# A change to a kernel

A Trainium2 kernel in raw Bass. Each change is traced through the code before it is run; then its result is given, and at the end why.

## The inputs

From the reference program:

~~~python
kernel_name = 'mk_adaln_d2_jaxref_r8_079e14'
~~~

The reference program's inputs, by name, type and shape:

~~~text
L0_attn_x: float32 [16, 512, 128]
L0_attn_A: float32 [128, 16, 16]
L0_attn_Bp: float32 [128, 16]
L0_attn_Cp: float32 [128, 16]
L0_attn_Dp: float32 [128]
L0_attn_Wg: float32 [128, 128]
L0_attn_bg: float32 [128]
L0_attn_gamma: float32 [128]
L0_attn_beta: float32 [128]
L0_ffn_gate_w: float32 [128, 8]
L0_ffn_gate_b: float32 [8]
L0_ffn_expert_w: float32 [8, 128, 128]
L0_ffn_expert_b: float32 [8, 128]
L0_c: float32 [16, 128]
L0_wmod: float32 [128, 768]
L1_attn_Wq: float32 [128, 128]
L1_attn_bq: float32 [128]
L1_attn_Wk: float32 [128, 128]
L1_attn_bk: float32 [128]
L1_attn_Wv: float32 [128, 128]
L1_attn_bv: float32 [128]
L1_attn_Wo: float32 [128, 128]
L1_attn_bo: float32 [128]
L1_ffn_norm_scale: float32 [128]
L1_ffn_gate_w: float32 [128, 8]
L1_ffn_gate_b: float32 [8]
L1_ffn_mlp1_w: float32 [8, 128, 512]
L1_ffn_mlp1_b: float32 [8, 512]
L1_ffn_mlp2_w: float32 [8, 256, 128]
L1_ffn_mlp2_b: float32 [8, 128]
L1_c: float32 [16, 128]
L1_wmod: float32 [128, 768]
~~~

## The kernel

This version passes the check below. Parts that the changes do not touch are left out, as marked.

~~~python
from contextlib import ExitStack
import concourse.bass as bass
from concourse import mybir
from concourse.alu_op_type import AluOpType as ALU
F32 = mybir.dt.float32
BF16 = mybir.dt.bfloat16
I32 = mybir.dt.int32
U32 = mybir.dt.uint32
ACT = mybir.ActivationFunctionType
AX = mybir.AxisListType
P = 128
D = 128
C = 4
# ... lines 14 to 17 left out
HD = D // H
# ... lines 19 to 29 left out
def build(nc, a, out):
    B = a["x"].shape[0]
    NI = B // U
    TILES = B * C
# ... lines 34 to 37 left out
    with ctx:
# ... lines 39 to 43 left out
        def sem(name):
            phase_sems.append(nc.alloc_semaphore(name=name))
# ... lines 46 to 56 left out
        ps = ctx.enter_context(nc.psum_tensor("ps", [P, 8, 512], F32))
# ... lines 58 to 74 left out
        with ExitStack() as sc:
# ... lines 76 to 79 left out
            GQ = G // FOURS
# ... lines 81 to 382 left out
                    def modulated(b):
                        act.wait_ge(s_nt, b + 1)
                        if b >= U:
                            act.wait_ge(s_xr, b - U + 1)
                        nc.scalar.activation(h_t[b % U][:, :], ps[:, TURN + b % 2, :], ACT.Identity,
                                             bias=mod_t[:, SA0, b:b + 1], scale=mod_t[:, CA0, b:b + 1]).then_inc(s_h, 1)
# ... lines 389 to 452 left out
                    def back(b):
                        pe.wait_ge(s_xr, b + 1)
                        if b >= 2:
                            pe.wait_ge(s_w, b - 1)
                        for c in range(C):
                            last = nc.tensor.transpose(ps[:, BACK1 + b % 2, c * P:(c + 1) * P], nrm[b % NB][:, c, :], ident)
                        last.then_inc(s_xt, 1)
# ... lines 460 to 531 left out
                def done(self, name, v):
                    if self.exists(v):
                        self.eng.wait_ge(s2[name], self.value(U, v + 1))
# ... lines 535 to 637 left out
        with ExitStack() as sc:
# ... lines 639 to 664 left out
            moments = sb("moments", [P, 6 * C, 2], scope=sc)
            equal = sb("equal", [P, C, E], scope=sc)
            largest = sb("largest", [P, C], scope=sc)
# ... lines 668 to 685 left out
            def done(eng, name, w):
                if exists(w):
                    eng.wait_ge(s[name], w + 1)
# ... lines 689 to 695 left out
            with nc.Block() as block:
# ... lines 697 to 717 left out
                    def spread(w):
                        expert(sp, "masked", w - W, E - 1)
                        landed(sp, s_kept, w)
                        sp.dma_start(wide[w % W][:, :, :], hot_dram[w % W].partition_broadcast(P)).then_inc(s_wide[w % W], 16)
# ... lines 722 to 785 left out
                def _(act):
# ... lines 787 to 804 left out
                    def norm_x(w):
                        if exists(w):
                            done(act, "x_shift", w)
                            done(act, "turned", w - 2)
                            for c in range(C):
                                t = w * C + c
                                last = nc.scalar.activation(xn[w % 2][:, c, :], x_tok[:, t, :], ACT.Identity, bias=shift_x[:, t:t + 1],
                                                            scale=rs_x[:, t:t + 1])
                            last.then_inc(s["normed"], 1)
                    def feat(w):
                        if exists(w):
                            done(act, "turned", w)
                            expert(act, "masked", w - W, E - 1)
                            nc.scalar.activation(f_t[w % W][:, :], ps[:, TURN, :], ACT.Identity, bias=mod_t[:, SB0, w:w + 1],
                                                 scale=mod_t[:, CB0, w:w + 1]).then_inc(s["feat"], 1)
# ... lines 820 to 850 left out
                def _(dve):
# ... lines 852 to 896 left out
                    def added(w):
                        if exists(w):
                            done(dve, "moe_ps", w)
                            nc.vector.tensor_tensor(tiles(x_tok, w), tiles(x_tok, w), ps[:, BACK, :].rearrange("p (c d) -> p c d", c=C), ALU.add).then_inc(s["added"], 1)
# ... lines 901 to 953 left out
                def _(pe):
                    def turn(w):
                        if exists(w):
                            done(pe, "feat", w - 1)
                            done(pe, "normed", w)
                            for c in range(C):
                                last = nc.tensor.transpose(ps[:, TURN, c * P:(c + 1) * P], xn[w % 2][:, c, :], ident)
                            last.then_inc(s["turned"], 1)
                    def logits(w):
                        if exists(w):
                            done(pe, "lg", w - 1)
                            done(pe, "feat", w)
                            for c in range(C):
                                last = nc.tensor.matmul(ps[:, LOGIT, c * E:(c + 1) * E], f_t[w % W][:, c * P:(c + 1) * P], gw0[:, :], start=True, stop=True)
                            last.then_inc(s["lg_ps"], 1)
# ... lines 969 to 1023 left out
        S = 2
        SP = S * P
# ... lines 1026 to 1030 left out
        V = 8
        GT = 4
        AW = 10
        FT = 32
        YW = 16
        assert 2 * C * P * AW - E * (SP - 1) > (FT - 1) * SP
        BT = -(-(2 * TILES // S + E - 1) // V) * V
# ... lines 1038 to 1060 left out
        with ExitStack() as sc:
# ... lines 1062 to 1064 left out
            lg_t = sb("lg_t", [P, P], scope=sc)
# ... lines 1066 to 1068 left out
            ns = sb("ns", [P, 1], scope=sc)
# ... lines 1070 to 1080 left out
            KB = 3
# ... lines 1082 to 1093 left out
            lg = sb("lg", [P, 2, C * P], scope=sc)
            v1 = [sb(f"v1{j}", [P, C, VE, H], scope=sc) for j in range(2)]
            kvb = sb("kvb", [P, KB * HD * D], scope=sc)
            kv = [kvb[:, j * HD * D:(j + 1) * HD * D].rearrange("p (e d) -> p e d", d=D) for j in range(KB)]
            qc = [sb(f"qc{j}", [P, HD, P], scope=sc) for j in range(2)]
# ... lines 1099 to 1123 left out
            rank = sb("rank", [P, C, E], scope=sc)
# ... lines 1125 to 1136 left out
            XT, YB, HB = V * S * PAY, YW * S * D, C * D
# ... lines 1138 to 1146 left out
            WO, SPREAD, PAY_TURN, RANK = 6, 6, 6, 6
# ... lines 1148 to 1150 left out
            w2 = sb("w2", [P, E * 2 * D], scope=sc)
# ... lines 1152 to 1155 left out
            x_t = [qd[:, v * SP:(v + 1) * SP] for v in range(2)]
            WC = 4
            w1c = [(ex, lg)[j // 2][:, j % 2, :] for j in range(WC)]
            b1 = sb("b1", [P, E * NF], scope=sc)
            limit = sb("limit", [P, 1], scope=sc)
            s_w1 = [sem(f"p4_weights{j}") for j in range(WC)]
            glu = [qk[0][:, v, :].rearrange("p (f t) -> p f t", f=2) for v in range(2)]
            lin = [qk[1][:, v, :].rearrange("p (f t) -> p f t", f=2) for v in range(2)]
            gs = [nrm0[v][:, :, :].rearrange("p c d -> p (c d)").rearrange("p (f t) -> p f t", f=2) for v in range(2)]
            act_t = [f_t[v][:, :].rearrange("p (f t) -> p f t", f=2) for v in range(2)]
            yw = [room[:, XT + v * S * D:XT + (v + 1) * S * D].rearrange("p (c d) -> p c d", c=S) for v in range(YW)]
# ... lines 1167 to 1176 stand in the diff
            gates = payb[:, 0:B * D].rearrange("p (b d) -> p b d", d=D)
            s_gate = sem("p5_gates")
            s_sum = sem("p5_sum")
# ... lines 1180 to 1182 left out
            moe_names = ("weights", "x_ps", "x_t", "hg_ps", "h_ps", "glu", "lin", "gs", "a",
                     "y_ps", "yw", "second", "own", "dest", "split", "bias")
            m = {nm: sem(f"p4_{nm}") for nm in moe_names}
            s_in = [sem(f"p4_rows{v}") for v in range(V)]
            s_out = [sem(f"p4_out{v}") for v in range(YW)]
            def done(eng, name, v):
                if 0 <= v < BT:
                    eng.wait_ge(m[name], v + 1)
            def grouped(eng, name, v, per=1, k=1):
                if 0 <= v < BT:
                    eng.wait_ge(m[name], per * (v // GT) + k)
            def rows_in(eng, v):
                eng.wait_ge(s_in[v % V], 16 * (v // V + 1))
            def rows_out(eng, v):
                if 0 <= v < BT:
                    eng.wait_ge(s_out[v % YW], 16 * S * (v // YW + 1))
            def pack_of(eng, v):
                return eng.value_load(packs[0:1, v // V:v // V + 1], min_val=0, max_val=E ** V - 1)
            def expert_of(eng, packed, v):
                return eng.snap((packed >> (3 * (v % V))) & (E - 1), min_val=0, max_val=E - 1)
            seen = {}
            def need(eng, name, count):
                if count > seen.get((eng, name), 0):
                    eng.wait_ge(s[name], count)
                    seen[eng, name] = count
# ... lines 1208 to 1219 left out
            with nc.Block() as block:
                @block.sync
                def _(sp):
# ... lines 1223 to 1245 left out
                    sp.dma_start(number[:, :], a["numbers"][0:BT].partition_broadcast(P)).then_inc(s["experts"], 16)
                    sp.dma_start(w2[:, :], a["w2"].rearrange("p e k d -> p (e k d)")).then_inc(m["weights"], 16)
# ... lines 1248 to 1260 left out
                    def pads():
                        sp.wait_ge(s["place"], 2)
                        sp.wait_ge(s["padrow"], 2)
                        for e in range(E):
                            row = sp.value_load(counts[0:1, e:e + 1], min_val=e * CAP, max_val=(e + 1) * CAP - SP)
                            sp.dma_start(rows_of[bass.ds(row, SP), :].rearrange("(p c) d -> p c d", c=S), far[:, :, :]).then_inc(s["pads"], 16)
                    def second_part():
                        sp.wait_ge(s["pads"], 16 * E)
                        for j in range(PB):
                            sp.wait_ge(s_scat[j], 16 * SCATTERS * (B // PB))
# ... lines 1271 to 1280 stand in the diff
                        done(sp, "x_ps", v - V)
                        grouped(sp, "dest", v - V)
                        sp.dma_start(xt[:, v % V, :, :], rows_of[bass.ds(at, SP), :].rearrange("(p c) d -> p c d", c=S)).then_inc(s_in[v % V], 16)
                        e = expert_of(sp, packed, v)
                        done(sp, "h_ps", v - WC)
                        sp.dma_start(w1c[v % WC], a["w1"][:, bass.ds(e, 1), :].rearrange("p e i -> p (e i)")).then_inc(s_w1[v % WC], 16)
                        if v == FT:
# ... lines 1288 to 1291 left out
                    for j in range(WC):
                        sp.wait_ge(s_w1[j], 16 * (BT // WC))
# ... lines 1294 to 1304 left out
                def _(pool):
# ... lines 1306 to 1323 left out
                    def send(w, i):
                        if exists(w):
# ... lines 1326 to 1328 left out
                            need(pool, "extra", w + 1)
                            t, slot = i // 2, i % 2
# ... lines 1331 to 1337 stand in the diff
                        send(n - 5, 0)
                        products(n, 1)
                        send(n - 5, 1)
                        send(n - 5, 2)
                        products(n, 2)
                        send(n - 5, 3)
# ... lines 1344 to 1351 stand in the diff
                            need(pool, "mv", w + 1)
                            need(pool, "sh", w - 1)
                            need(pool, "normed", w - 1)
# ... lines 1355 to 1357 left out
                    def square_root(w):
                        if exists(w):
                            need(pool, "sq", w + 1)
                            need(pool, "pay", w - 1)
                            nc.gpsimd.tensor_scalar(rm[w % 2][:, :], ms[w % 2][:, :], EPS, None, ALU.add).then_inc(s["me"], 1)
                            need(pool, "me", w + 1)
                            nc.gpsimd.tensor_tensor(rm[w % 2][:, :], rm[w % 2][:, :], k("minus_half")[:, 0:C], ALU.pow).then_inc(s["rm"], 1)
                    def place_rows(v):
                        done(pool, "yw", v)
                        for c in range(S):
                            nc.gpsimd.indirect_dma_start(parts, bass.IndirectOffsetOnAxis(ap=dest[:, v % YW, c:c + 1], axis=0),
                                                         yw[v % YW][:, c, :], None).then_inc(s_out[v % YW], 16)
# ... lines 1370 to 1388 stand in the diff
                        pool.wait_ge(s_scat[j], 16 * SCATTERS * (B // PB))
                    for v in range(BT - YW, BT):
                        rows_out(pool, v)
                @block.scalar
                def _(act):
# ... lines 1394 to 1403 left out
                    def variance_root(w):
                        if exists(w):
                            need(act, "lv", w + 1)
                            nc.scalar.activation(rv[w % 2][:, :], rv[w % 2][:, :], ACT.Exp, scale=-0.5).then_inc(s["rs"], 1)
                    def square_log(w):
                        if exists(w):
                            need(act, "sq", w + 1)
                            need(act, "pay", w - 1)
                            nc.scalar.activation(rm[w % 2][:, :], ms[w % 2][:, :], ACT.Ln, bias=eps[:, :], scale=1.0 / D).then_inc(s["me"], 1)
                    def square_root(w):
                        if exists(w):
                            need(act, "me", w + 1)
                            nc.scalar.activation(rm[w % 2][:, :], rm[w % 2][:, :], ACT.Exp, scale=-0.5).then_inc(s["rm"], 1)
                    def payload(w):
                        if exists(w):
# ... lines 1419 to 1423 left out
                            nc.scalar.activation(pay[w % PB][:, :, D:D + 1], place[:, :].unsqueeze(2), ACT.Copy, bias=float(2 * C * P * w)).then_inc(s["pay"], 1)
# ... lines 1425 to 1474 left out
                    def spread(w):
                        if exists(w):
                            need(act, "spread_ps", w + 1)
                            need(act, "att", w)
                            nc.scalar.activation(rb[:, :], ps[:, SPREAD, :], ACT.Copy).then_inc(s["spread"], 1)
                    def projected(w):
                        if exists(w):
                            need(act, "folded", 1)
                            need(act, "wo", w + 1)
                            need(act, "wo_ps", w)
                            nc.scalar.activation(wom[:, :], ps[:, WO, :], ACT.Identity, bias=mod_t[:, GA_BO, w:w + 1],
                                                 scale=mod_t[:, GA1, w:w + 1]).then_inc(s["wo_t"], 1)
                    def weigh(w):
                        if exists(w):
# ... lines 1489 to 1493 left out
                            nc.scalar.activation(pay[w % PB][:, :, D + 1:D + 2], idf[:, 1, :].unsqueeze(2), ACT.Copy).then_inc(s["labels"], 1)
                            need(act, "ee", w + 1)
                            nc.scalar.activation(wts[:, 2, :], wts[:, 1, :], ACT.Copy, bias=1.0).then_inc(s["e1"], 1)
                    def weigh_late(w):
                        if exists(w):
# ... lines 1499 to 1501 left out
                            nc.scalar.activation(pay[w % PB][:, :, D + 1:D + 2], idf[:, 1, :].unsqueeze(2), ACT.Copy).then_inc(s["labels"], 1)
                            nc.scalar.activation(wts[:, 1, :], wts[:, 0, :], ACT.Tanh, scale=0.5).then_inc(s["ee"], 1)
                            need(act, "ee", w + 1)
                            nc.scalar.activation(pay[w % PB][:, :, D + 3:D + 4], wts[:, 1, :].unsqueeze(2), ACT.Copy)
                            nc.scalar.activation(pay[w % PB][:, :, D + 2:D + 3], wts[:, 1, :].unsqueeze(2), ACT.Copy, scale=-0.5, bias=0.5).then_inc(s["extra"], 1)
                    def logarithm(w):
                        if exists(w):
                            need(act, "cor", w + 1)
                            nc.scalar.activation(lg[:, :, :], lg[:, :, :], ACT.Ln).then_inc(s["ln"], 1)
                    def squares(w):
                        if exists(w):
                            need(act, "h4", w + 1)
# ... lines 1514 to 1520 stand in the diff
                            last.then_inc(s["sq"], 1)
                    def feat(w):
                        if exists(w):
                            need(act, "turned", w + 1)
# ... lines 1525 to 1527 left out
                            nc.scalar.activation(f_t[w % 2][:, :], ps[:, X_TURN, :], ACT.Identity, bias=mod_t[:, SA1, w:w + 1],
                                                 scale=mod_t[:, CA1, w:w + 1]).then_inc(s["feat"], 1)
                    def normed(w):
                        if exists(w):
# ... lines 1532 to 1537 left out
                            last.then_inc(s["normed"], 1)
                    def logits_kept(w):
                        if exists(w):
                            need(act, "lg_ps", w + 1)
                            need(act, "lg_back", w)
                            nc.scalar.activation(lg_t[:, :], ps[:, LOGIT, 0:P], ACT.Copy).then_inc(s["lg_t"], 1)
                    def turned_pay(w):
                        if exists(w):
                            need(act, "pay_ps", w + 1)
# ... lines 1547 to 1553 stand in the diff
                        relu_keys(n - 3)
                        values(n - 3)
                        variance_log(n - 6)
                        variance_root(n - 6)
                        logits_kept(n - 8)
                        squares(n - 7)
# ... lines 1560 to 1565 left out
                        spread(n - 4)
                        payload(n - 7)
                        turned_pay(n - 7)
                        norm0(n)
# ... lines 1570 to 1577 stand in the diff
                    need(act, "turned", B)
                    def drain(v):
                        r, at = divmod(v, ROUND)
# ... lines 1581 to 1629 stand in the diff
                        act.dma_start(out[b].rearrange("(c p) d -> p c d", p=P), x_tok[:, b * C:(b + 1) * C, :]).then_inc(s_done, 16)
                    act.wait_ge(s_done, 16 * B)
                @block.vector
                def _(dve):
# ... lines 1634 to 1668 left out
                    nc.vector.tensor_copy(earlier[:, :], k("before"))
# ... lines 1670 to 1681 left out
                    def divided(w):
                        if exists(w):
                            need(dve, "red", C * (w + 1))
                            need(dve, "spread", w + 1)
                            need(dve, "wo", w)
                            nc.vector.tensor_tensor(g_t[:, :], ps[:, NUM, :], rb[:, :], ALU.mult).then_inc(s["att"], 1)
                    def weighted(w, c):
# ... lines 1689 to 1694 left out
                            nc.vector.tensor_tensor(qc[g % 2][:, :, :], cum(g), q_in, ALU.mult).then_inc(s["qc"], 1)
                    def denominators(w):
                        if exists(w):
                            need(dve, "den", w + 1)
                            need(dve, "spread_ps", w)
                            nc.vector.reciprocal(rden[0:DP, :], ps[0:DP, DEN, 0:P]).then_inc(s["rden"], 1)
# ... lines 1701 to 1727 left out
                            nc.vector.tensor_tensor(skv[w % 2][:, :, :, :], state_ps(), mask, ALU.mult).then_inc(s["ds"], 1)
# ... lines 1729 to 1734 left out
                    def residual(w):
                        if exists(w):
                            need(dve, "wo_ps", w + 1)
                            nc.vector.tensor_tensor(seq(w), seq(w), ps[:, BACK, :].rearrange("p (c d) -> p c d", c=C), ALU.add).then_inc(s["x3"], 1)
                    def moments(w):
# ... lines 1740 to 1750 left out
                    def shifted(w):
                        if exists(w):
                            need(dve, "rs", w + 1)
                            need(dve, "normed", w - 1)
                            nc.vector.scalar_tensor_tensor(sh[w % 2][:, :], mv[w % 2][:, :, 0], -1.0, rv[w % 2][:, :], ALU.mult, ALU.mult).then_inc(s["sh"], 1)
                    def modulated(w):
                        if exists(w):
                            dve.wait_ge(s_rows[w % W], 16 * (w // W) + 16)
                            need(dve, "normed", w + 1)
                            nc.vector.tensor_tensor(h_of(w)[:, :, :], h_of(w)[:, :, :], rows[w % W][:, 0:1, :].to_broadcast([P, C, D]), ALU.mult).then_inc(s["cb"], 1)
                            need(dve, "cb", w + 1)
                            nc.vector.tensor_tensor(h_of(w)[:, :, :], h_of(w)[:, :, :], rows[w % W][:, 1:2, :].to_broadcast([P, C, D]), ALU.add).then_inc(s["h4"], 1)
# ... lines 1763 to 1767 left out
                    def added(w):
                        if exists(w):
                            need(dve, "gx", w + 1)
                            nc.vector.tensor_tensor(seq(w), seq(w), gx[w % 2][:, :, :], ALU.add).then_inc(s["x4"], 1)
                    def logits(w):
                        if exists(w):
                            need(dve, "lg_back", w + 1)
                            need(dve, "idx", w)
                            nc.vector.tensor_tensor(logit[:, :, :], ps[:, LOGIT, 0:P].rearrange("p (t e) -> p t e", t=C)[:, :, 0:E],
                                                    gb[:, :, :].to_broadcast([P, C, E]), ALU.add).then_inc(s["lg"], 1)
                    def largest(w):
                        if exists(w):
                            need(dve, "lg", w + 1)
                            for t in range(C):
                                last = nc.vector.max(top[:, t, :], logit[:, t, :])
                            last.then_inc(s["max"], 1)
                    def chosen(w):
# ... lines 1785 to 1809 left out
                    def ranked(w):
                        if exists(w):
# ... lines 1812 to 1815 left out
                            nc.vector.tensor_tensor(rank[:, :, :], ps[:, RANK, 0:C * E].rearrange("p (e t) -> p t e", e=E),
                                                    slot0[:, :].unsqueeze(1).to_broadcast([P, C, E]), ALU.add).then_inc(s["rank"], 1)
                    def placed(w):
                        if exists(w):
                            need(dve, "rank", w + 1)
# ... lines 1821 to 1833 stand in the diff
                            if w >= 2:
                                dve.wait_ge(s_scat[(w - 2) % PB], 16 * SCATTERS * ((w - 2) // PB + 1))
                            nc.vector.tensor_copy(posu[w % 2][:, :, :], pos[:, :, :]).then_inc(s["posu"], 1)
                    def numbers():
# ... lines 1838 to 1844 left out
                        nc.vector.tensor_scalar(beside[:, :, 0], number[:, :], float(SP), float(2 * TILES * P), ALU.mult, ALU.add).then_inc(s["beside"], 1)
# ... lines 1846 to 1854 left out
                    def tiles_of_experts(second):
# ... lines 1856 to 1878 left out
                    def experts_of_tiles(second):
# ... lines 1880 to 1890 left out
                    def rows_of_tiles(second):
# ... lines 1892 to 1895 left out
                        nc.vector.tensor_tensor(digits[:, pk, :], ex_.rearrange("p (i v) -> p i v", v=V),
                                                k("powers").unsqueeze(1).to_broadcast([P, n // V, V]), ALU.mult)
                        link(nc.vector.tensor_scalar(ro, ro, float(SP), None, ALU.mult))
                        link(nc.vector.scalar_tensor_tensor(ro, ex_, float(CAP), ro, ALU.mult, ALU.add))
# ... lines 1900 to 1914 stand in the diff
                        corrected(n)
# ... lines 1916 to 1923 stand in the diff
                        shifted(n - 3)
                        gated(n - 4)
                        weighted(n - 1, 3)
                        moments(n - 2)
                        first_cum(n)
                        if n == 4:
                            numbers()
                        added(n - 5)
# ... lines 1932 to 1953 stand in the diff
                            experts_of_tiles(True)
# ... lines 1955 to 1965 stand in the diff
                    need(dve, "k_ps", B)
                    need(dve, "v_ps", B)
                    need(dve, "q_ps", B)
                    def weights_and_places(v):
                        at, gi, tiles = slice(v % YW, v % YW + GT), slice(v % V, v % V + GT), slice(v, v + GT)
# ... lines 1971 to 1974 left out
                        nc.vector.tensor_tensor(own[:, 0, at, :], xt[:, gi, :, D + 1], of_tile, ALU.is_equal).then_inc(m["second"], 1)
                        grouped(dve, "second", v)
                        nc.vector.tensor_scalar(own[:, 1, at, :], own[:, 0, at, :], 1.0, None, ALU.mult)
                        nc.vector.tensor_tensor(own[:, 3, at, :], own[:, 0, at, :], xt[:, gi, :, D + 3], ALU.mult).then_inc(m["own"], 1)
                        grouped(dve, "own", v, 4, 1)
                        nc.vector.tensor_tensor(own[:, 1, at, :], own[:, 1, at, :], xt[:, gi, :, D], ALU.add).then_inc(m["own"], 1)
                        done(dve, "yw", v + GT - 1 - YW)
                        nc.vector.tensor_tensor(own[:, 2, at, :], own[:, 3, at, :], xt[:, gi, :, D + 2], ALU.add)
                        grouped(dve, "own", v, 4, 2)
                        nc.vector.tensor_tensor(own[:, 1, at, :], own[:, 1, at, :], surplus[:, tiles].unsqueeze(2).to_broadcast([P, GT, S]), ALU.max).then_inc(m["own"], 1)
                        grouped(dve, "own", v, 4, 3)
                        nc.vector.tensor_tensor(own[:, 1, at, :], own[:, 1, at, :], beside[:, tiles, :], ALU.min).then_inc(m["own"], 1)
# ... lines 1987 to 2014 stand in the diff
                        drain(v)
                    def summed(b):
# ... lines 2017 to 2031 left out
                def _(pe):
# ... lines 2033 to 2078 left out
                    def sums(w, c):
# ... lines 2080 to 2086 left out
                    def reduced(w, c):
# ... lines 2088 to 2102 left out
                    def turned(w):
# ... lines 2104 to 2114 left out
                    def denominators(w):
# ... lines 2116 to 2134 left out
                    def spread(w):
# ... lines 2136 to 2147 left out
                    def projected(w):
# ... lines 2149 to 2158 left out
                    def back(w):
# ... lines 2160 to 2170 left out
                    def turn_pay(w):
# ... lines 2172 to 2215 left out
                    def ranks(w):
                        if exists(w):
# ... lines 2218 to 2227 left out
                            to = ps[:, RANK, 0:C * E].rearrange("p (e t) -> p e t", e=E)
# ... lines 2229 to 2233 left out
                    def logits(w):
# ... lines 2235 to 2248 left out
                    def logits_back(w):
                        if exists(w):
                            need(pe, "v", issued["values"])
                            need(pe, "x3", issued["back"])
                            need(pe, "qd", issued["first_cum"])
                            need(pe, "lg_t", issued["logits"])
                            need(pe, "lg", issued["logits_back"])
# ... lines 2256 to 2262 stand in the diff
                        reduced(n - 2, 0)
                        reduced(n - 2, 1)
                        back(n - 3)
                        spread(n - 2)
                        states(n - 1)
                        ranks(n - 6)
# ... lines 2269 to 2272 left out
                        reduced(n - 2, 2)
                        reduced(n - 2, 3)
                        keys(n)
                        sums(n - 1, 0)
                        denominators(n - 1)
                        values(n)
# ... lines 2279 to 2284 stand in the diff
                    need(pe, "rden", B)
# ... lines 2286 to 2291 stand in the diff
                            last.then_inc(m["x_ps"], 1)
                    def drain(v):
# ... lines 2294 to 2341 stand in the diff
                            pe.wait_ge(s["place"], 3 if v >= FT else 1)
                            ahead = pack_of(pe, v)
def constants():
    import numpy as np
    q = np.arange(P)
    parts = dict(
        ident=np.eye(P),
        upto=q[:, None] <= q[None],
        before=q[:, None] < q[None],
# ... lines 2351 to 2359 left out
def layouts(i):
# ... lines 2361 to 2366 left out
    return dict(
# ... lines 2368 to 2378 left out
        ns=i["L1_ffn_norm_scale"], gw1=i["L1_ffn_gate_w"], gb1=i["L1_ffn_gate_b"],
        w1=np.concatenate([w1[:, :, 0::2], w1[:, :, 1::2]], 2).transpose(1, 0, 2),
        b1=np.concatenate([b1[:, 0::2], b1[:, 1::2]], 1),
        w2=i["L1_ffn_mlp2_w"].reshape(E, 2, P, D).transpose(2, 0, 1, 3), b2=i["L1_ffn_mlp2_b"])
# ... lines 2383 to 2396 left out
~~~

## The check

Each version is built for the chip and then run in the instruction-level simulator with its race detector on. The run must end, and the outputs must be finite and agree with the reference within bounds. A version can fail by a data race, a semaphore race, a deadlock, NaN or inf, wrong values, a read of memory that it has not written, or a refusal by the build. The simulator fills memory that was never written with NaN and refuses most reads of bytes that still belong to an earlier tile. The race detector takes semaphore waits and drains, with what follows from them, as order. Queue order serves between TensorE's matmuls and transposes, except in the row-tile case below; on another engine it does not order a compute instruction's write after an earlier compute instruction's read, whatever the distance. It also counts as data races, when nothing orders them, two engines on one PSUM bank and 32-partition quadrant, reads included; two matmuls from different row tiles of one tiling mode into one bank and quadrant; and two Pool instructions in which different Q7 cores both read or both write the same 16 partitions, the cores being counted from each operand's start partition. A wait on an engine's compute instruction covers its earlier compute instructions. Most reads of SBUF or PSUM bytes last written under another tensor's name are refused, padding included.

## Change 1, to the kernel above

~~~diff
--- before.py
+++ after.py
@@ -1167,10 +1167,20 @@
             own = sb("own", [P, 4, YW, S], scope=sc)
             dest = sb("dest", [P, YW, S], U32, scope=sc)
             ROUND = 5
-            ROUNDS = 4
-            PADS = 4
-            PLAN = 18
+            ROUNDS = 5
+            PLAN = 23
             X_PS, Y_PS, H_PS = 0, 1, 2
+            WIDE = 30
+            spare = [kvb[:, j * C * P:(j + 1) * C * P].rearrange("p (f t) -> p f t", f=2) for j in range(4)]
+            for ring, more in zip((glu, lin, gs, act_t), spare):
+                ring.append(more)
+            x_t.append(kvb[:, 4 * C * P:4 * C * P + SP])
+            def of(v):
+                return v % 2 if v < WIDE else v % 3
+            def before(v):
+                return v - 2 if v < WIDE + 2 else v - 3
+            def second_layer(v):
+                return v - 2 if v < WIDE + 2 else v - 3 if v > WIDE + 2 else -1
             Q = 8
             flat = [q[:, :, :].rearrange("p a b -> p (a b)") for q in qk + [ex, lg, qc[0]]] + [kvb[:, q * HD * D:(q + 1) * HD * D] for q in range(KB)]
             part = [q.rearrange("p (c j d) -> p c j d", c=C, j=2) for q in flat]
@@ -1271,10 +1281,11 @@
                         sp.wait_ge(s["place"], 3)
                         need(sp, "pay_ps", B)
                     for v in range(BT):
-                        if v == FT - PADS:
+                        if v == FT:
                             pads()
-                        if v == FT:
                             second_part()
+                        if v < V:
+                            need(sp, "tri", B * C - C + v // 2)
                         if v % V == 0:
                             packed = pack_of(sp, v)
                         at = sp.value_load(meta[0:1, v:v + 1], min_val=0, max_val=E * CAP - SP)
@@ -1331,7 +1342,7 @@
                             nc.gpsimd.indirect_dma_start(
                                 rows_of, bass.IndirectOffsetOnAxis(ap=posu[w % 2][:, slot, t:t + 1], axis=0),
                                 pay[w % PB][:, t, :], None).then_inc(s_scat[w % PB], 16)
-                    for n in range(B + 1):
+                    for n in range(B):
                         send(n - 6, 6)
                         products(n, 0)
                         send(n - 6, 7)
@@ -1344,8 +1355,8 @@
                         products(n, 3)
                         send(n - 5, 4)
                         send(n - 5, 5)
-                    send(B - 5, 6)
-                    send(B - 5, 7)
+                    send(B - 6, 6)
+                    send(B - 6, 7)
                     def variance_root(w):
                         if exists(w):
                             need(pool, "init", 3)
@@ -1370,19 +1381,19 @@
                     placed_rows = 0
                     for v in range(ROUNDS * ROUND):
                         r, at = divmod(v, ROUND)
+                        if v >= 4 and v % 3:
+                            place_rows(placed_rows)
+                            placed_rows += 1
                         if at == 0:
-                            variance_root(B - 2 + r)
+                            variance_root(B - 3 + r)
                         if at == 1:
-                            square_root(B - 3 + r)
+                            square_root(B - 4 + r)
                         if at == 4:
                             for i in range(SCATTERS if r == ROUNDS - 1 else SCATTERS // 2):
-                                send(B - 4 + r, i)
+                                send(B - 5 + r, i)
                         if at == 0 and r:
                             for i in range(SCATTERS // 2, SCATTERS):
-                                send(B - 5 + r, i)
-                        if v >= 3 and v % 2:
-                            place_rows(placed_rows)
-                            placed_rows += 1
+                                send(B - 6 + r, i)
                     for v in range(placed_rows, BT):
                         place_rows(v)
                     for j in range(PB):
@@ -1514,7 +1525,7 @@
                             need(act, "sq", w)
                             need(act, "me", w - 1)
                             for c in range(C):
-                                if w < B - 3:
+                                if w < B - 4:
                                     last = nc.scalar.activation(junk[:, c, :], h_of(w)[:, c, :], ACT.Square, accum_out=ms[w % 2][:, c:c + 1])
                                 else:
                                     last = nc.scalar.activation(junk[:, c, :], h_of(w)[:, c, :], ACT.Square, scale=D ** -0.5, accum_out=ms[w % 2][:, c:c + 1])
@@ -1547,7 +1558,7 @@
                             need(act, "lg_ps", w)
                             nc.scalar.activation(p_t[:, :], ps[:, PAY_TURN, :], ACT.Copy).then_inc(s["pay_t"], 1)
                     nc.scalar.preload_act_table_set("natural_log_exp_and_others")
-                    for n in range(B + 4):
+                    for n in range(B + 3):
                         abs_keys(n - 3)
                         exponentials(n - 3)
                         ones_added(n - 3)
@@ -1570,8 +1581,9 @@
                         abs_queries(n - 2)
                         normed(n - 6)
                         relu_queries(n - 2)
+                    spread(B - 1)
                     nc.scalar.preload_act_table_set("gelu_apprx_sigmoid_and_others")
-                    projected(B - 1)
+                    projected(B - 2)
                     act.wait_ge(s["place"], 1)
                     act.wait_ge(s["weights"], 3 * 16)
                     need(act, "den", B)
@@ -1581,49 +1593,55 @@
                         if r >= ROUNDS:
                             return
                         if at == 0:
-                            logits_kept(B - 4 + r)
-                            squares(B - 3 + r)
+                            logits_kept(B - 5 + r)
+                            squares(B - 4 + r)
+                        if v == 1:
+                            projected(B - 1)
                         if at == 2:
-                            normed(B - 2 + r)
-                            weigh_late(B - 4 + r)
-                            payload(B - 3 + r)
+                            normed(B - 3 + r)
+                            weigh_late(B - 5 + r)
+                            payload(B - 4 + r)
                         if at == 3:
-                            turned_pay(B - 3 + r)
+                            turned_pay(B - 4 + r)
                     def turned(v):
                         if v < BT:
-                            done(act, "h_ps", v - 2)
+                            done(act, "h_ps", v - 3)
                             done(act, "x_ps", v)
-                            nc.scalar.activation(x_t[v % 2][:, :], ps[:, X_PS, 0:SP], ACT.Copy, scale=ns[:, :]).then_inc(m["x_t"], 1)
+                            if v < 3:
+                                need(act, "tri", B * C)
+                            nc.scalar.activation(x_t[v % 3][:, :], ps[:, X_PS, 0:SP], ACT.Copy, scale=ns[:, :]).then_inc(m["x_t"], 1)
                     ahead = pack_of(act, 0)
                     turned(0)
-                    for v in range(BT + 2):
+                    turned(1)
+                    for v in range(BT + 3):
                         if v % V == 0:
                             packed = ahead
-                        turned(v + 1)
+                        turned(v + 2)
                         if v < BT:
                             e = expert_of(act, packed, v)
-                            bank = H_PS + 2 * (v % 2)
+                            bank = H_PS + 2 * of(v)
                             done(act, "hg_ps", v)
                             if v < 2:
                                 need(act, "red", B * C)
+                            done(act, "gs", before(v))
                             for f in range(2):
-                                last = nc.scalar.activation(glu[v % 2][:, f, :], ps[:, bank, f * SP:(f + 1) * SP], ACT.Relu,
+                                last = nc.scalar.activation(glu[of(v)][:, f, :], ps[:, bank, f * SP:(f + 1) * SP], ACT.Relu,
                                                             bias=b1[:, bass.ds(e * NF + f, 1)], scale=-1.0)
                             last.then_inc(m["glu"], 1)
-                            done(act, "a", v - 2)
+                            done(act, "a", before(v))
                             done(act, "glu", v)
-                            nc.scalar.activation(gs[v % 2][:, :, :], glu[v % 2][:, :, :], ACT.Gelu_apprx_sigmoid, bias=limit[:, :], scale=-1.0).then_inc(m["gs"], 1)
+                            nc.scalar.activation(gs[of(v)][:, :, :], glu[of(v)][:, :, :], ACT.Gelu_apprx_sigmoid, bias=limit[:, :], scale=-1.0).then_inc(m["gs"], 1)
                         drain(v)
                         if v % V == V - 2 and v + 2 < BT:
                             act.wait_ge(s["place"], 3 if v + 2 >= FT else 1)
                             ahead = pack_of(act, v + 2)
-                        if v >= 2:
-                            u = (v - 2) % YW
-                            grouped(act, "dest", v - 2)
-                            rows_out(act, v - 2 - YW)
-                            done(act, "y_ps", v - 2)
+                        y = second_layer(v)
+                        if y >= 0:
+                            grouped(act, "dest", y)
+                            rows_out(act, y - YW)
+                            done(act, "y_ps", y)
                             for c in range(S):
-                                last = nc.scalar.activation(yw[u][:, c, :], ps[:, Y_PS, c * D:(c + 1) * D], ACT.Copy, scale=own[:, 2, u, c:c + 1])
+                                last = nc.scalar.activation(yw[y % YW][:, c, :], ps[:, Y_PS, c * D:(c + 1) * D], ACT.Copy, scale=own[:, 2, y % YW, c:c + 1])
                             last.then_inc(m["yw"], 1)
                     for b in range(B):
                         act.wait_ge(s_total, b + 1)
@@ -1821,13 +1839,13 @@
                             need(dve, "pos", w)
                             nc.vector.tensor_tensor(sel[:, :, :, :], hot[:, :, :, :], rank[:, :, :].unsqueeze(1).to_broadcast([P, 2, C, E]), ALU.mult).then_inc(s["sel"], 1)
                             to = pay[w % PB]
-                            if w < B - 4:
+                            if w < B - 5:
                                 need(dve, "e1", w + 1)
                                 nc.vector.reciprocal(to[:, :, D + 2], wts[:, 2, :]).then_inc(s["p1"], 1)
                             need(dve, "sel", w + 1)
                             need(dve, "posu", w)
                             nc.vector.tensor_reduce(pos[:, :, :], sel[:, :, :, :], AX.X, ALU.add).then_inc(s["pos"], 1)
-                            if w < B - 4:
+                            if w < B - 5:
                                 need(dve, "p1", w + 1)
                                 nc.vector.scalar_tensor_tensor(to[:, :, D + 3], wts[:, 1, :], -1.0, to[:, :, D + 2], ALU.add, ALU.mult).then_inc(s["extra"], 1)
                             need(dve, "pos", w + 1)
@@ -1900,15 +1918,11 @@
                         link(nc.vector.tensor_reduce(packf[:, pk], digits[:, pk, :], AX.X, ALU.add))
                         nc.vector.tensor_copy(packs[:, pk], packf[:, pk])
                         nc.vector.tensor_copy(meta[:, at:at + n], ro).then_inc(s["place"], 1)
-                    for n in range(B + 1):
+                    for n in range(B):
                         weighted(n - 1, 0)
-                        if n == B:
-                            tiles_of_experts(False)
                         denominators(n - 1)
                         correction(n)
                         weighted(n - 1, 1)
-                        if n == B:
-                            experts_of_tiles(False)
                         logits(n - 5)
                         largest(n - 5)
                         chosen(n - 5)
@@ -1916,8 +1930,6 @@
                         softplus(n)
                         residual(n - 2)
                         weighted(n - 1, 2)
-                        if n == B:
-                            rows_of_tiles(False)
                         states(n)
                         ranked(n - 5)
                         placed(n - 5)
@@ -1932,22 +1944,32 @@
                         prefixes(n)
                         modulated(n - 3)
                         divided(n - 1)
+                        if n == B - 1:
+                            tiles_of_experts(False)
+                    weighted(B - 1, 0)
+                    denominators(B - 1)
+                    experts_of_tiles(False)
+                    weighted(B - 1, 1)
+                    rows_of_tiles(False)
+                    weighted(B - 1, 2)
+                    weighted(B - 1, 3)
+                    divided(B - 1)
                     need(dve, "beside", 3)
                     done_early()
                     def drain(v):
                         r, at = divmod(v, ROUND)
-                        if v == 0:
-                            residual(B - 1)
-                        if v == 1:
-                            moments(B - 1)
+                        if at == 0 and r < 2:
+                            residual(B - 2 + r)
+                        if at == 1 and r < 2:
+                            moments(B - 2 + r)
                         if r < ROUNDS and at == 1:
-                            shifted(B - 2 + r)
-                            logits(B - 4 + r)
-                            largest(B - 4 + r)
-                            chosen(B - 4 + r)
+                            shifted(B - 3 + r)
+                            logits(B - 5 + r)
+                            largest(B - 5 + r)
+                            chosen(B - 5 + r)
                         if r < ROUNDS and at == 3:
-                            placed(B - 4 + r)
-                            modulated(B - 2 + r)
+                            placed(B - 5 + r)
+                            modulated(B - 3 + r)
                         if v == PLAN:
                             tiles_of_experts(True)
                         if v == PLAN + 1:
@@ -1955,11 +1977,11 @@
                         if v == PLAN + 2:
                             rows_of_tiles(True)
                         if v == PLAN + 4:
-                            added(B - 4)
-                        for w in range(B - 3, B):
-                            if v == PLAN + 5 + 2 * (w - B + 3):
+                            added(B - 5)
+                        for w in range(B - 4, B):
+                            if v == PLAN + 5 + 2 * (w - B + 4):
                                 gated(w)
-                            if v == PLAN + 6 + 2 * (w - B + 3):
+                            if v == PLAN + 6 + 2 * (w - B + 4):
                                 added(w)
                     need(dve, "red", B * C)
                     need(dve, "den", B)
@@ -1987,28 +2009,28 @@
                         grouped(dve, "own", v, 4, 4)
                         nc.vector.tensor_copy(dest[:, at, :], own[:, 1, at, :]).then_inc(m["dest"], 1)
                     def product(v):
-                        done(dve, "y_ps", v - 2)
+                        done(dve, "y_ps", before(v))
                         done(dve, "lin", v)
                         done(dve, "gs", v)
-                        nc.vector.scalar_tensor_tensor(act_t[v % 2][:, :, :], lin[v % 2][:, :, :], -6.0, gs[v % 2][:, :, :], ALU.max, ALU.mult).then_inc(m["a"], 1)
+                        nc.vector.scalar_tensor_tensor(act_t[of(v)][:, :, :], lin[of(v)][:, :, :], -6.0, gs[of(v)][:, :, :], ALU.max, ALU.mult).then_inc(m["a"], 1)
                     need(dve, "place", 1)
                     ahead = pack_of(dve, 0)
                     for v in range(BT):
                         if v % V == 0:
                             packed = ahead
                         e = expert_of(dve, packed, v)
-                        bank = H_PS + 2 * (v % 2)
+                        bank = H_PS + 2 * of(v)
                         done(dve, "h_ps", v)
-                        done(dve, "a", v - 2)
+                        done(dve, "a", before(v))
                         for f in range(2):
-                            last = nc.vector.tensor_scalar(lin[v % 2][:, f, :], ps[:, bank + 1, f * SP:(f + 1) * SP],
+                            last = nc.vector.tensor_scalar(lin[of(v)][:, f, :], ps[:, bank + 1, f * SP:(f + 1) * SP],
                                                            b1[:, bass.ds(e * NF + 2 + f, 1)], 8.0, ALU.add, ALU.min)
                         last.then_inc(m["lin"], 1)
                         if v % V == V - 2 and v + 2 < BT:
                             dve.wait_ge(s["place"], 3 if v + 2 >= FT else 1)
                             ahead = pack_of(dve, v + 2)
                         if v < ROUNDS * ROUND and v % ROUND == 3:
-                            ranked(B - 4 + v // ROUND)
+                            ranked(B - 5 + v // ROUND)
                         product(v)
                         if v % GT == 0:
                             weights_and_places(v)
@@ -2256,7 +2278,7 @@
                             issued["logits_back"] += 1
                             need(pe, "lg_t", w + 1)
                             nc.tensor.transpose(ps[:, LOGIT, 0:P], lg_t[:, :], ident).then_inc(s["lg_back"], 1)
-                    for n in range(B + 2):
+                    for n in range(B + 1):
                         logits_back(n - 6)
                         turned(n)
                         sums(n - 2, 2)
@@ -2279,6 +2301,14 @@
                         sums(n - 1, 1)
                         logits(n - 5)
                         projected(n - 2)
+                    sums(B - 1, 2)
+                    reduced(B - 1, 0)
+                    reduced(B - 1, 1)
+                    spread(B - 1)
+                    sums(B - 1, 3)
+                    reduced(B - 1, 2)
+                    reduced(B - 1, 3)
+                    projected(B - 1)
                     pe.wait_ge(s["place"], 1)
                     need(pe, "qc", B * C)
                     need(pe, "att", B)
@@ -2286,6 +2316,8 @@
                     def turn(v):
                         if v < BT:
                             done(pe, "x_t", v - 1)
+                            if v == 0:
+                                need(pe, "qc", B * C - 1)
                             rows_in(pe, v)
                             for c in range(S):
                                 last = nc.tensor.transpose(ps[:, X_PS, c * P:(c + 1) * P], xt[:, v % V, c, 0:D], ident)
@@ -2294,48 +2326,54 @@
                         r, at = divmod(v, ROUND)
                         if r >= ROUNDS:
                             return
-                        if v == 0:
-                            back(B - 1)
+                        if at == 0 and r < 2:
+                            back(B - 2 + r)
                         if at == 1:
-                            logits_back(B - 4 + r)
+                            logits_back(B - 5 + r)
                         if at == 2:
-                            ranks(B - 4 + r)
+                            ranks(B - 5 + r)
                         if at == 3:
-                            turn_pay(B - 3 + r)
+                            turn_pay(B - 4 + r)
                         if at == 4:
-                            logits(B - 3 + r)
+                            logits(B - 4 + r)
                     turn(0)
-                    packed = before = None
-                    for v in range(BT + 2):
-                        turn(v + 1)
+                    turn(1)
+                    for v in range(BT + 3):
+                        turn(v + 2)
                         if v < BT:
-                            bank = H_PS + 2 * (v % 2)
+                            bank = H_PS + 2 * of(v)
                             done(pe, "x_t", v)
                             pe.wait_ge(s_w1[v % WC], 16 * (v // WC + 1))
-                            done(pe, "lin", v - 2)
-                            done(pe, "glu", v - 2)
+                            done(pe, "lin", before(v))
+                            done(pe, "glu", before(v))
+                            if v == WIDE + 2:
+                                need(pe, "rank", B)
+                                need(pe, "lg", B)
+                                need(pe, "pay_t", B)
+                                need(pe, "lg_t", B)
                             for f in range(NF):
-                                last = nc.tensor.matmul(ps[:, bank + f // 2, (f % 2) * SP:(f % 2 + 1) * SP], w1c[v % WC][:, f * P:(f + 1) * P], x_t[v % 2][:, :],
+                                last = nc.tensor.matmul(ps[:, bank + f // 2, (f % 2) * SP:(f % 2 + 1) * SP], w1c[v % WC][:, f * P:(f + 1) * P], x_t[v % 3][:, :],
                                                         start=True, stop=True)
                                 if f == 1:
                                     last.then_inc(m["hg_ps"], 1)
                             last.then_inc(m["h_ps"], 1)
                         drain(v)
-                        if v >= 2:
-                            if (v - 2) % V == 0:
+                        y = second_layer(v)
+                        if y >= 0:
+                            if y % V == 0:
                                 packed = ahead
-                            e = expert_of(pe, packed, v - 2)
-                            if v == 2:
+                            e = expert_of(pe, packed, y)
+                            if y == 0:
                                 pe.wait_ge(m["weights"], 16)
                                 pe.wait_ge(m["split"], 7)
-                            done(pe, "yw", v - 3)
-                            done(pe, "a", v - 2)
+                            done(pe, "yw", y - 1)
+                            done(pe, "a", y)
                             nc.tensor.matmul(ps[:, Y_PS, 0:S * D].rearrange("p (c d) -> p c d", c=S), one[:, :],
                                              b2x[:, bass.ds(e * D, D)].unsqueeze(1).to_broadcast([P, S, D]), start=True, stop=False)
                             for c in range(S):
                                 to = ps[:, Y_PS, c * D:(c + 1) * D]
                                 for j in range(2):
-                                    last = nc.tensor.matmul(to, act_t[v % 2][:, j, c * P:(c + 1) * P], w2[:, bass.ds(e * (2 * D) + j * D, D)],
+                                    last = nc.tensor.matmul(to, act_t[of(y)][:, j, c * P:(c + 1) * P], w2[:, bass.ds(e * (2 * D) + j * D, D)],
                                                             start=False, stop=(c == S - 1 and j == 1))
                             last.then_inc(m["y_ps"], 1)
                         if v % V == 1 and v < BT:
~~~

### Trace

1. Hunks in order.
 - Setup: ROUNDS 4→5, PLAN 18→23, PADS gone; third slots for `glu/lin/gs/act_t/x_t` in `kvb`; new `of`, `before`, `second_layer`.
 - sp: `pads()` moves from v=28 to v=32; `need(sp,"tri",…)` for v<V.
 - pool: loop shortened to `range(B)`, sends and roots shifted by one, `place_rows` cadence changed.
 - act: thresholds become B-4; loop `range(B+3)`; added `spread(B - 1)` before the preload; `projected(B - 2)` after it, `projected(B - 1)` at drain 1; x_t ring of 3; look-ahead of 2.
 - dve: threshold B-5; loop `range(B)` plus a tail; drains shifted.
 - pe: loop `range(B+1)` plus a tail; `back` for B-2 and B-1 moves to drains 0 and 5; banks 6/7 join H from v=32.

2. Ring helpers. `of`: v=30→0, 31→1, 32→2, 33→0. `before`: 30→28, 31→29, 32→29, 33→30, 34→31. Each is the slot's previous user, and slot 2 is fresh at 32. `second_layer`: 31→29, 32→-1, 33→30, BT+2→BT-1, so every y occurs once. For `packed`, y=32 comes at v=35 while `ahead` was loaded at v=33 (pack 4); y=30 at v=33 still uses pack 3. Consistent.

3. `kvb` space and ownership. 4·512+256 = 2304 floats of KB·HD·D are used; HD = D/H is not printed as a number, but HD=8 already gives 3072. Could attention still be reading `kvb` when x_t[2] is written at v=2? `if v < 3: need(act, "tri", B * C)` stands before that write. The exact incrementer of `tri` is in left-out lines; by name and count it is PE's `sums`. For lin[2] and act_t[2], dve has `need(dve, "red", B * C)`. All views carry the name `kvb`. The later `part` loads read `parts`, which depends on all tile outputs.

4. Banks 6/7 at v=32. H_PS+2·2 = 6 and 7. Among the users of bank 6 are `WO, SPREAD, PAY_TURN, RANK`; K_PS, LOGIT and BACK are assigned in left-out lines. PE waits for rank, lg, pay_t and lg_t at B. dve's lg for B-1 is issued at drain 21, after `residual(B-1)` at drain 5, so x3 follows. act's pay_t for B-1 comes at drain 18, after `projected(B-1)`. These waits cover the late readers.

5. Pool and the plan. Loop sends reach w=B-6, and drains send B-5..B-1, the second half one round later except for B-1, which is sent whole. `place_rows(13)` sits at pool v=23 and needs yw(13), act v=15; act's drain at 22 needs pool v=20, which needs yw(11), act v=13. No cycle. `placed(B-1)` is at dve drain 23 = PLAN, called before `tiles_of_experts(True)`.

6. Coverage of the shifted calls. Act loop n≤B+2: squares(n-7)→B-5 with drains from B-4; logits_kept(n-8)→B-6 with drains from B-5; normed(n-6)→B-4 with drains from B-3. PE: back(n-3)→B-3 with drains B-2, B-1; ranks(n-6)→B-6 with drains from B-5. Counts are complete.

7. Order of `spread` and `projected` on act. The old loop ended at n=B+3 with `projected(B - 1)` after it, so the loop's `projected` call must be n-5. Every line of that loop is printed except 1560-1565, and those stand before `spread(n - 4)`. So the old order at n=B+3 was projected(B-2), then spread(B-1). The new order is loop end at n=B+2 with projected(B-3) and spread(B-2), then `spread(B - 1)`, the preload, `projected(B - 2)`. The two are swapped.

8. Does the swap matter? On PE, the loop's last trip n=B ends with `projected(n - 2)` = projected(B-2), writing `ps[:, WO, :]`, bank 6. The tail then runs sums(B-1,2), reduced(B-1,0), reduced(B-1,1), `spread(B - 1)`, which fills the bank act reads as `ps[:, SPREAD, :]`. WO = SPREAD = 6, and both act reads take the whole bank. PE spread(B-1) therefore reuses the bank that holds WO(B-2), which act reads only in `projected(B - 2)`.

9. What held PE's spread before? In the old loop `back(n - 3)` stands just above `spread(n - 2)`. back(B-2) uses `wom`, filled by act's projected(B-2) (`wo_t` = B-1), so spread(B-1) came after that read. The change moves back(B-2) to `drain(0)`, so this cover is gone. PE `spread`'s own waits (lines 2136-2147) are left out. The printed `logits_back` lists a wait for the readers of other things PE has issued (`need(pe, "x3", issued["back"])`, `need(pe, "lg_t", issued["logits"])`).

10. Case one: PE spread waits for the reader of the issued WO, `wo_t` ≥ B-1. That increment is only in act's projected(B-2). Act queues it behind spread(B-1), whose line is `need(act, "spread_ps", w + 1)`, that is spread_ps ≥ B, raised only by PE spread(B-1). PE waits for act and act waits for PE: a closed cycle on every schedule.

11. Case two: PE spread has no such wait. It overwrites WO(B-2) and raises spread_ps; act reads SPREAD, then projected(B-2) reads bank 6 holding spread values and scales them into `wom`. The read is ordered after the overwrite through spread_ps, so it would surface as wrong values for sequence B-2. Could any other line get projected(B-2) executed before? Act has no other call of it, and PE has no other bank for WO. Neither case works.

12. Other engines. dve `divided(B - 1)` needs red and `spread` at B, so it stalls behind the same cycle, as do PE projected(B-1) and everything after. All earlier items are satisfiable, so the run reaches this point.

13. Weighing. The swap at steps 7-11 is certain and met at the attention tail, before any expert tile finishes. The Trainium skill's PSUM page says two engines on one bank and quadrant must be kept apart by semaphores; with several users of bank 6, an explicit wait in PE's `spread` is the likelier form. The forecast is a deadlock between act's spread(B-1) and PE's spread(B-1), with wrong values as the alternative if the unseen lines lack the wait.

Verdict before the run: it deadlocks (chance of passing: 6 in 100).

### Result

The version deadlocked.

~~~text
DeadlockException: Deadlock detected!
simulate(): machine quiescent with 7 timeline(s) still parked — deadlock:
  Core 0: ACT waits for PE, PE waits for ACT.
  Core 0: ACT is stuck at I-9481 (EventSemaphore, just before kernel.py:1490): p3_spread_ps (Sem135) is 15 and must be >= 16. PE I-18365 (Matmult, kernel.py:2168) would add 1, but comes 4 instructions after I-18361, where PE is stuck.
  Core 0: PE is stuck at I-18361 (EventSemaphore, just before kernel.py:2168): p3_wo_t (Sem142) is 14 and must be >= 15. ACT I-9486 (Activation, kernel.py:1496) would add 1, but comes 4 instructions after I-9481, where ACT is stuck; 1 more instruction would add to it.
  Core 0: PL is stuck at I-7788 (TensorScalarPtr, kernel.py:1373): p3_sq (Sem155) is 12 and must be >= 13. ACT I-9533 (Activation, kernel.py:1531) would add 1, but comes 25 instructions after I-9481, where ACT is stuck; 3 more instructions would add to it.
  Core 0: DVE is stuck at I-13384 (EventSemaphore, just before kernel.py:1713): p3_tri (Sem125) is 63 and must be >= 64. PE I-18374 (Matmult, kernel.py:2107) would add 1, but comes 12 instructions after I-18361, where PE is stuck.
  Core 0: SP is stuck at I-5315 (RegisterAlu, just before kernel.py:1297): p4_h_ps (Sem216) is 0 and must be >= 1. PE I-18415 (Matmult, kernel.py:2355) would add 1, but comes 46 instructions after I-18361, where PE is stuck; 71 more instructions would add to it.
~~~

## Trying a fix

Steps 7 to 10, case one, found this fault. ACT, held on `p3_spread_ps` at 15 of 16, is in `spread(B - 1)`; PE, held on `p3_wo_t` at 14 of 15, awaits `projected(B - 2)` behind it. The repair moves that call ahead of `spread(B - 1)`.

~~~diff
--- before.py
+++ after.py
@@ -1582,7 +1582,7 @@
                         normed(n - 6)
                         relu_queries(n - 2)
+                    projected(B - 2)
                     spread(B - 1)
                     nc.scalar.preload_act_table_set("gelu_apprx_sigmoid_and_others")
-                    projected(B - 2)
                     act.wait_ge(s["place"], 1)
                     act.wait_ge(s["weights"], 3 * 16)
~~~

ACT's `projected(B - 2)` needs only `wo` at B-1 and `wo_ps` at B-2, both raised in PE's loop by `projected(B - 2)` and, likely, `back(B - 3)`. It then raises `wo_t` to 15, and PE's spread can raise `spread_ps` to 16. Counts and space stay the same. The remaining risk is a second fault in the drains, the third ring slots or banks 6 and 7, which the run had not reached on ACT, DVE or PE. Chance of passing: 66 in 100.

The patched version passed the check.

The run confirms that ACT and PE get past the crossed waits and that the rest of the kernel meets the check; the patched version was not run on a chip. The patch cures the fault by restoring an order, and keeps all else of the change. The forecast says ACT's `projected(B - 2)` "needs only" `wo` and `wo_ps`; `need(act, "folded", 1)` stands there too. Its "likely" for `back(B - 3)` rests on left-out lines.

## Why change 1 failed

The deciding rule comes from code and message: an engine parked at a wait does not reach its later increments. Before the change, ACT's loop order protected these lines. The Trainium skill's page on debugging hangs names unsatisfiable waits as a cause, so a chip would hang too (not run).

The trace in hindsight. The forecast before the run was right, by the right cause. Steps 7, 8 and 10 decided it. Step 10 rested on a left-out wait in PE's `spread`; the message shows that wait, so step 11's alternative falls away. Step 7's place for the loop's `projected` was inferred; the count of `wo_t` bears out the index n-5, while the place before `spread(n - 4)` rests on the left-out lines 1560-1565.

Step 12, "`divided(B - 1)` needs red and `spread` at B, so it stalls": false as to place. DVE halts earlier, at p3_tri 63 of 64, likely in `weighted(B - 1, 3)`.

Step 5, "act's drain at 22 needs pool v=20": no printed line shows it. With B = 16, `normed` and `payload` there name sequences that do not exist, and `weigh_late`'s waits are left out.

The patched version's pass settles steps 3 and 4 for the simulator only.

To carry over. When a software-pipelined loop is cut short and its last trips are written out by hand, check that no engine's tail puts an increment that another engine awaits behind a wait that only that other engine's later work can meet. For a shared buffer, such as a PSUM bank, compare the order of its readers with the order in which the writing engine reuses it.
